# A change to a kernel

A Trainium2 kernel in raw Bass. Each change is traced through the code before it is run; then its result is given, and at the end why.

## The inputs

From the reference program:

~~~python
kernel_name = 'mk_adj_resnorm_d4_adj_r2_b1f5b5'
~~~

The reference program's inputs, by name, type and shape:

~~~text
x: float32 [128, 128, 128]
adj: float32 [128, 128, 128]
nodemask: float32 [128, 128]
L0_gnn_W: float32 [128, 128]
L0_gnn_bias: float32 [128]
L0_gnn_prelu_a: float32 []
L1_gnn_weight: float32 [128, 128]
L1_gnn_bias: float32 [128]
L2_gnn_weight: float32 [5, 128, 128]
L2_gnn_w_ih: float32 [384, 128]
L2_gnn_w_hh: float32 [384, 128]
L2_gnn_b_ih: float32 [384]
L2_gnn_b_hh: float32 [384]
L3_gnn_W1: float32 [5, 128, 256]
L3_gnn_b1: float32 [5, 256]
L3_gnn_W2: float32 [5, 256, 128]
L3_gnn_b2: float32 [5, 128]
L3_gnn_fusion_w: float32 [5]
~~~

## The kernel

This version passes the check below. Parts that the changes do not touch are left out, as marked.

~~~python
from contextlib import ExitStack
import concourse.bass as bass
from concourse import mybir
ALU = mybir.AluOpType
ACT = mybir.ActivationFunctionType
F32 = mybir.dt.float32
F32R = mybir.dt.float32r
F16 = mybir.dt.float16
AX_X = mybir.AxisListType.X
P = 128
EPS = 1e-5
RUNS = [[(0, 25)], [(0, 9)], [(0, 1), (9, 6)], [(6, 3), (12, 3)], [(3, 3), (9, 3)]]
SIZES = [sum(n for _, n in runs) for runs in RUNS]
OFFS = [sum(SIZES[:g]) for g in range(len(SIZES))]
SLOTS = sum(SIZES)
NODES = SIZES[0]
NG = len(RUNS)
SQ = [n * n for n in SIZES]
SQ_OFFS = [sum(SQ[:g]) for g in range(NG)]
def graph_stack_kernel(nc, x, adj, nodemask, w0, bias0, prelu_a, w1, bias1, gw, w_ih, w_hh,
                       b_ih, b_hh, l3_w1, l3_b1, l3_w2, l3_b2, fusion_w, out):
    B, N, D = x.shape
    L = gw.shape[0]
    G4 = 4
    STEPS_A = B // G4
    ITERS = B // (2 * G4)
    GC = 16
    STEPS_C = B // GC
    PAIRS = GC // 2
    ON_POOL = 8
    ON_ACT = GC - ON_POOL
    GATE = 3 * D
    HC = l3_w1.shape[2] // P
    CS = GC * SLOTS
    SMALL = 6 + NG + NG * HC
    assert N == P and D == P
    an_dram = nc.dram_tensor("an_dram", (B, sum(SQ)), F32, kind="Internal").ap()
    adj_nm = adj.rearrange("s n m -> n s m")
    x_nm = x.rearrange("s n d -> n s d")
    out_nm = out.rearrange("s n d -> n s d")
    ctx = ExitStack()
    with ctx:
        def sem(name):
            return ctx.enter_context(nc.semaphore(name))
        def sb(name, shape, dt=F32, scope=ctx):
            return scope.enter_context(nc.sbuf_tensor(name, shape, dt))
        x2 = sb("x2", [P, B * D])
# ... lines 48 to 56 left out
        nbn = sb("nbn", [P, 1])
# ... lines 58 to 70 left out
        psum = ctx.enter_context(nc.psum_tensor("psum", [P, 8 * 512], F32))
        bank = [psum[:, i * 512:(i + 1) * 512] for i in range(8)]
# ... lines 73 to 86 left out
        ADJ = [sb(f"adj{i}", [P, G4 * N], scope=sa) for i in range(4)]
        X0 = [sb(f"x0_{i}", [P, G4 * D], scope=sa) for i in range(4)]
        ADJT = [sb(f"adjT{i}", [P, G4 * N], scope=sa) for i in range(4)]
# ... lines 90 to 92 left out
        U = sb("u", [P, G4 * D], scope=sa)
        V = sb("v", [P, G4 * D], scope=sa)
# ... lines 95 to 101 left out
        VE0, VE1 = (sb(f"ve{i}", [P, G4], scope=sa) for i in range(2))
        RS0 = [sb(f"rs0_{i}", [P, G4], scope=sa) for i in range(2)]
        RS1 = [sb(f"rs1_{i}", [P, G4], scope=sa) for i in range(2)]
        sa.close()
        m2 = sb("m2", [P, B // 2 * 2 * SLOTS])
        n2 = sb("n2", [P, B // 2 * 2 * SLOTS])
        sbb = ExitStack()
        ADJR = [sb(f"adjr{s}", [P, G4 * N], scope=sbb) for s in range(2)]
        A16 = [sb(f"a16_{s}", [P, G4 * N], F16, scope=sbb) for s in range(2)]
        X2S = [sb(f"x2s{s}", [P, G4 * D], scope=sbb) for s in range(2)]
        HT = [sb(f"ht{s}", [P, G4 * N], scope=sbb) for s in range(2)]
        HT_HI = [sb(f"hth{s}", [P, G4 * N], F32R, scope=sbb) for s in range(2)]
        HT_LO = [sb(f"htl{s}", [P, G4 * N], F32R, scope=sbb) for s in range(2)]
        PT_HI = [sb(f"pth{s}", [P, G4 * N], F32R, scope=sbb) for s in range(2)]
        PT_LO = [sb(f"ptl{s}", [P, G4 * N], F32R, scope=sbb) for s in range(2)]
        HN_HI = [sb(f"hnh{s}", [P, G4 * D], F16, scope=sbb) for s in range(2)]
        HN_LO = [sb(f"hnl{s}", [P, G4 * D], F16, scope=sbb) for s in range(2)]
        RT = [sb(f"rt{s}", [P, G4 * N], scope=sbb) for s in range(2)]
        ZW = [sb(f"zw{s}", [P, G4 * N], scope=sbb) for s in range(2)]
        ZH = [sb(f"zh{s}", [P, G4 * N], scope=sbb) for s in range(2)]
        YB = [sb(f"yb{s}", [P, G4 * D], scope=sbb) for s in range(2)]
        STB = [sb(f"stb{s}", [P, G4 * 6], scope=sbb) for s in range(2)]
        MVB = [sb(f"mvb{s}", [P, G4 * 2], scope=sbb) for s in range(2)]
        VEB = [sb(f"veb{s}", [P, G4], scope=sbb) for s in range(2)]
        RSB = [sb(f"rsb{s}", [P, G4], scope=sbb) for s in range(2)]
        sbb.close()
        X3S = sb("x3s", [P, PAIRS * D])
        SP_T = sb("sp_t", [P, CS])
        HID = [sb(f"hid{c}", [P, CS]) for c in range(HC)]
        TT = sb("tt", [P, CS])
        TN = sb("tn", [P, PAIRS * P])
        OT = sb("ot", [P, CS])
        YO = sb("yo", [P, 2 * GC * D])
        STC = sb("stc", [P, GC * 6])
        MVC = sb("mvc", [P, 2 * GC * 2])
        VEC = sb("vec", [P, GC])
        RSC = sb("rsc", [P, 2 * GC])
        NMC = sb("nmc", [P, 2 * GC])
# ... lines 140 to 155 left out
        l3_ld = sem("l3_ld")
# ... lines 157 to 167 left out
        def sem2(name):
            return [sem(f"{name}{s}") for s in range(2)]
        b_ldx, b_lda, b_a16 = sem2("b_ldx"), sem2("b_lda"), sem2("b_a16")
        b_t0, b_h0 = sem2("b_t0"), sem2("b_h0")
        b_hnh, b_hnl, b_hth, b_htl = sem2("b_hnh"), sem2("b_hnl"), sem2("b_hth"), sem2("b_htl")
        b_at, b_ph, b_pl = sem2("b_at"), sem2("b_ph"), sem2("b_pl")
        b_R, b_I, b_Z = sem2("b_R"), sem2("b_I"), sem2("b_Z")
        b_r, b_t1, b_t2, b_z, b_n = sem2("b_r"), sem2("b_t1"), sem2("b_t2"), sem2("b_z"), sem2("b_n")
        b_zh, b_hn, b_q, b_h, b_tp = sem2("b_zh"), sem2("b_hn"), sem2("b_q"), sem2("b_h"), sem2("b_tp")
        b_ye, b_ym = sem2("b_ye"), sem2("b_ym")
        b_y, b_bs, b_mv, b_ve, b_rs, b_x3 = (sem2("b_y"), sem2("b_bs"), sem2("b_mv"), sem2("b_ve"),
                                             sem2("b_rs"), sem2("b_x3"))
        c_ldx, c_s, c_st = sem("c_ldx"), sem("c_s"), sem("c_st")
        c_h = [sem(f"c_h{c}") for c in range(HC)]
        c_rh = [sem(f"c_rh{c}") for c in range(HC)]
        c_t, c_tt, c_tts, c_n, c_tn = sem("c_t"), sem("c_tt"), sem("c_tts"), sem("c_n"), sem("c_tn")
        c_nm = sem("c_nm")
        c_yoh = sem("c_yoh")
        c_dev = sem("c_dev")
# ... lines 187 to 191 left out
        def steps_a(role):
            last_lag = 4
            total = STEPS_A + last_lag
            def peeled(k):
                role(k, k % 4, lambda lag: 0 <= k - lag < STEPS_A)
            return peeled, total
        def run_a(eng, role):
            peeled, total = steps_a(role)
            for k in range(4):
                peeled(k)
            with eng.Fori(1, STEPS_A // 4) as j:
                for m in range(4):
                    role(j * 4 + m, m, lambda lag: True)
            for k in range(STEPS_A, total):
                peeled(k)
        items = [(s, l) for l in range(L) for s in range(2)]
        W = G4 * N // 2
        lo_half, hi_half = slice(0, W), slice(W, 2 * W)
        def run_b(eng, half_step):
            n = len(items)
            def item(i, it):
                at = it + i // n
                if isinstance(at, int) and not 0 <= at < ITERS:
                    return None
                return (*items[i % n], at)
            def half(j, it):
                tails = [t if t and t[1] == L - 1 else None for t in (item(j - d, it) for d in (1, 3, 5))]
                half_step(item(j, it), item(j - 1, it), item(j + 1, it), tails)
            def body(it):
                for j in range(n):
                    half(j, it)
            half(-1, 0)
            body(0)
            with eng.Fori(1, ITERS - 1) as it:
                body(it)
            body(ITERS - 1)
            for j in range(5):
                half(n + j, ITERS - 1)
        def run_c(eng, step):
            for k in range(4):
                step(k, k % 2, lambda lag: k - lag >= 0)
            with eng.Fori(2, STEPS_C // 2) as j:
                for m in range(2):
                    step(j * 2 + m, m, lambda lag: True)
            for k in range(STEPS_C, STEPS_C + 3):
                step(k, k % 2, lambda lag: k - lag < STEPS_C)
        def wait_apart(eng, signal, value):
            eng.wait_ge(w_ident, 2)
            eng.wait_ge(signal, value)
        def slots(t, g):
            return t.rearrange("p (s c) -> p s c", c=SLOTS)[:, :, OFFS[g]:OFFS[g] + SIZES[g]]
        def slots2(lo, g):
            two = psum[:, lo * 512:(lo + 2) * 512].rearrange("p (b x) -> p b x", b=2)[:, :, 0:GC // 2 * SLOTS]
            return two.rearrange("p b (s c) -> p b s c", c=SLOTS)[:, :, :, OFFS[g]:OFFS[g] + SIZES[g]]
        def by_group(lo, g):
            c = GC * (OFFS[g] - NODES) if g else 0
            return bank[lo + (g > 0)][:, c:c + GC * SIZES[g]]
        def grp(t, g):
            return t[:, GC * OFFS[g]:GC * (OFFS[g] + SIZES[g])]
        def per_graph(ap, g):
            return ap.rearrange("p (s n) -> p s n", n=SIZES[g])
        def cols(t, i):
            return t[:, i * P:(i + 1) * P]
        def bc4(t):
            return t[:, :].unsqueeze(1).to_broadcast([P, G4, D])
        def v4(t):
            return t.rearrange("p (s d) -> p s d", s=G4)
        @block.sync
        def _(sp):
# ... lines 261 to 276 left out
            def load_a(k, m, has):
                if not has(0):
                    return
                if not (isinstance(k, int) and k < 4):
                    sp.wait_ge(a_w0, k - 3)
                sp.dma_start(v4(ADJ[m][:, :]), adj_nm[:, bass.ds(k * G4, G4), :]).then_inc(a_ld[m], 16)
                sp.dma_start(v4(X0[m][:, :]), x_nm[:, bass.ds(k * G4, G4), :]).then_inc(a_ld[m], 16)
            for k in range(4):
                load_a(k, k, lambda lag: True)
            sp.dma_start(adj25[:, :].rearrange("s (i j) -> s i j", i=NODES),
                         adj[:, 0:NODES, 0:NODES]).then_inc(w_ld_a25, 16)
            sp.dma_start(fw[:, :], fusion_w.partition_broadcast(P)).then_inc(w_ld_fw, 16)
            sp.dma_start(v1[:, :].rearrange("p (g e) -> p g e", g=NG),
# ... lines 290 to 295 left out
            def load_b(s, it):
                if not (isinstance(it, int) and it == 0):
                    sp.wait_ge(b_t0[s], it)
                    sp.wait_ge(b_hnl[s], L * it - (L - 1))
                    sp.wait_ge(b_a16[s], it)
                q = it * 2 + s
                sp.dma_start(X2S[s][:, :], x2[:, bass.ds(q * G4 * D, G4 * D)]).then_inc(b_ldx[s], 16)
                sp.dma_start(v4(ADJR[s][:, :]), adj_nm[:, bass.ds(q * G4, G4), :]).then_inc(b_lda[s], 16)
            sp.wait_ge(w_v, W_AN)
            sp.dma_start(an_dram, anT[:, :]).then_inc(an_st, 16)
# ... lines 306 to 314 left out
            for g in range(NG):
                at = 0
                for m0, cnt in RUNS[g]:
                    for par in range(2):
                        r, c = par * NODES + m0, par * SLOTS + OFFS[g]
                        sp.dma_start(m2v[r:r + cnt, :, c:c + SIZES[g]], an[g][at:at + cnt, par:B:2, :])\
                          .then_inc(l3_ld, 16)
                    at += cnt
                for par in range(2):
                    r = par * SLOTS + OFFS[g]
                    sp.dma_start(n2v[r:r + SIZES[g], :, r:r + SIZES[g]], an[g][:, par:B:2, :])\
                      .then_inc(l3_ld, 16)
            with sp.Fori(1, ITERS) as it:
                for s in range(2):
                    load_b(s, it)
            def step_c(k, m, has):
                if has(0):
                    if isinstance(k, int) and k == 0:
                        for s in range(2):
                            sp.wait_ge(b_x3[s], ITERS * G4)
                    else:
                        sp.wait_ge(c_s, k)
                    xv = x2[0:NODES, bass.ds(k * GC * D, GC * D)].rearrange("p (i t d) -> p i t d", t=2, d=D)
                    for par in range(2):
                        sp.dma_start(X3S[par * NODES:(par + 1) * NODES, :].rearrange("p (i d) -> p i d", d=D),
                                     xv[:, :, par, :]).then_inc(c_ldx, 16)
                if has(3):
                    sp.wait_ge(c_yoh, 2 * (k - 2))
                    sp.wait_ge(c_yop, k - 2)
                    h = (m + 1) % 2
                    sp.dma_start(out_nm[:, bass.ds((k - 3) * GC, GC), :],
                                 YO[:, h * GC * D:(h + 1) * GC * D].rearrange("p (s d) -> p s d", s=GC))\
                      .then_inc(c_out[h], 16)
            run_c(sp, step_c)
            for i in range(2):
                sp.wait_ge(c_out[i], 16 * (STEPS_C // 2))
        @block.gpsimd
        def _(pool):
            nc.gpsimd.memset(ident[:, :], 0.0).then_inc(w_ident, 1)
            pool.wait_ge(w_ident, 1)
# ... lines 355 to 362 left out
            def rstd(mv, ve, rs, n, s_mv, at, s_ve, s_rs):
                pool.wait_ge(s_mv, at)
                nc.gpsimd.tensor_tensor(ve[:, :], mv.rearrange("p (s t) -> p s t", t=2)[:, :, 1],
                                        eps[:, 0:n], ALU.add).then_inc(s_ve, 1)
                pool.wait_ge(s_ve, at)
                nc.gpsimd.tensor_tensor(rs, ve[:, :], half[:, 0:n], ALU.pow).then_inc(s_rs, 1)
            def step_a(k, m, has):
# ... lines 370 to 373 left out
                if has(2):
                    pool.wait_ge(a_x1, k - 1)
                    nc.gpsimd.tensor_tensor(v4(X1B[m % 2][:, :]), v4(X1[(m - 2) % 4][:, :]),
                                            bc4(bias1_bc), ALU.add).then_inc(a_x1b, 1)
                if has(3):
                    rstd(MV1[(m - 3) % 2][:, :], VE1, RS1[(m - 3) % 2][:, :], G4, a_mv1, k - 2, a_ve1, a_rs1)
# ... lines 380 to 384 left out
            for h in range(2):
                w = B // 2 * SLOTS
                nc.gpsimd.memset(n2[:, h * w:(h + 1) * w], 0.0).then_inc(n2_zero, 1)
                nc.gpsimd.memset(m2[:, h * w:(h + 1) * w], 0.0).then_inc(n2_zero, 1)
            def half_b(cur, prev, nxt, tails):
                if prev:
                    s, l, it = prev
                    n1 = it * L + l + 1
                    pool.wait_ge(b_z[s], n1)
                    nc.gpsimd.tensor_tensor(ZH[s][:, :], ZW[s][:, :], HT[s][:, :], ALU.mult)\
                      .then_inc(b_zh[s], 1)
                if nxt:
                    s, l, it = nxt
                    n1 = it * L + l + 1
                    pool.wait_ge(b_hth[s], n1)
                    if l == 0:
                        pool.wait_ge(b_h0[s], it + 1)
                    nc.gpsimd.tensor_tensor(HT_LO[s][:, :], HT[s][:, :], HT_HI[s][:, :].bitcast(F32),
                                            ALU.subtract).then_inc(b_htl[s], 1)
                if tails[0]:
                    s, l, it = tails[0]
                    q = it * 2 + s
                    wait_apart(pool, b_ye[s], it + 1)
                    nc.gpsimd.tensor_tensor(v4(YB[s][:, :]), v4(YB[s][:, :]),
                                            maskT[:, bass.ds(q * G4, G4)].unsqueeze(2).to_broadcast([P, G4, D]),
                                            ALU.mult).then_inc(b_ym[s], 1)
                    wait_apart(pool, b_ym[s], it + 1)
                    nc.gpsimd.tensor_tensor(YB[s][:, :], YB[s][:, :], x2[:, bass.ds(q * G4 * D, G4 * D)],
                                            ALU.add).then_inc(b_y[s], 1)
                if tails[1]:
                    s, l, it = tails[1]
                    rstd(MVB[s][:, :], VEB[s], RSB[s][:, :], G4, b_mv[s], it + 1, b_ve[s], b_rs[s])
            run_b(pool, half_b)
            def step_c(k, m, has):
                if has(3):
                    wait_apart(pool, c_rs, k - 2)
                    if has(5):
                        wait_apart(pool, c_out[(m + 1) % 2], (k - 3 - (m + 1) % 2) * 8)
                    c0, c1 = (m + 1) % 2 * GC + ON_ACT, (m + 1) % 2 * GC + GC
                    yo = YO[:, c0 * D:c1 * D].rearrange("p (s d) -> p s d", d=D)
                    nc.gpsimd.tensor_tensor(
                        yo, x2[:, bass.ds(((k - 3) * GC + ON_ACT) * D, ON_POOL * D)].rearrange("p (s d) -> p s d", d=D),
                        MVC[:, 2 * c0:2 * c1:2].unsqueeze(2).to_broadcast([P, ON_POOL, D]),
                        ALU.subtract).then_inc(c_dev, 1)
                    pool.wait_ge(c_dev, k - 2)
                    nc.gpsimd.tensor_tensor(yo, yo, RSC[:, c0:c1].unsqueeze(2).to_broadcast([P, ON_POOL, D]),
                                            ALU.mult).then_inc(c_yop, 1)
                if has(2) and has(4):
                    wait_apart(pool, c_yop, k - 3)
                    pool.wait_ge(c_yoh, 2 * (k - 3))
                if has(2):
                    rstd(MVC[:, m * GC * 2:(m + 1) * GC * 2], VEC, RSC[:, m * GC:(m + 1) * GC], GC,
                         c_mv, k - 1, c_ve, c_rs)
            run_c(pool, step_c)
        @block.scalar
        def _(act):
# ... lines 441 to 474 left out
            def split_x(s, it):
                act.wait_ge(b_ldx[s], 16 * it + 16)
                if not (isinstance(it, int) and it == 0):
                    act.wait_ge(b_at[s], it * L)
                nc.scalar.activation(HN_HI[s][:, :], X2S[s][:, :], ACT.Copy).then_inc(b_hnh[s], 1)
            def half_b(cur, prev, nxt, tails):
                if cur:
                    s, l, it = cur
                    act.wait_ge(b_at[s], it * L + l + 1)
                    nc.scalar.activation(PT_HI[s][:, :], bank[4 * s + 3][:, :], ACT.Copy)\
                      .then_inc(b_ph[s], 1)
                if prev:
                    s, l, it = prev
                    act.wait_ge(b_t2[s], 2 * (it * L + l + 1))
                    nc.scalar.activation(RT[s][:, hi_half], RT[s][:, hi_half], ACT.Tanh, bias=nbn[:, 0:1], scale=-1.0)\
                      .then_inc(b_n[s], 1)
                if nxt and nxt[1] == 0:
                    split_x(nxt[0], nxt[2])
                if cur:
                    s, l, it = cur
                    act.wait_ge(b_R[s], it * L + l + 1)
                    for part in (lo_half, hi_half):
                        nc.scalar.activation(RT[s][:, part], bank[4 * s + 0][:, part], ACT.Sigmoid,
                                             bias=brz[:, 0:1]).then_inc(b_r[s], 1)
                if nxt:
                    s, l, it = nxt
                    if l == 0:
                        act.wait_ge(b_t0[s], it + 1)
                        nc.scalar.activation(HT_HI[s][:, :], bank[4 * s + 2][:, :], ACT.Copy)\
                          .then_inc(b_hth[s], 1)
                    else:
                        act.wait_ge(b_h[s], 2 * (it * L + l))
                        nc.scalar.activation(HT_HI[s][:, :], HT[s][:, :], ACT.Copy).then_inc(b_hth[s], 1)
                if tails[0]:
                    s, l, it = tails[0]
                    act.wait_ge(b_tp[s], it * L + L)
                    nc.scalar.activation(YB[s][:, :], bank[4 * s + 0][:, :], ACT.Copy).then_inc(b_ye[s], 1)
                elif nxt and nxt[1] > 0:
                    s, l, it = nxt
                    act.wait_ge(b_tp[s], it * L + l)
                    nc.scalar.activation(HN_HI[s][:, :], bank[4 * s + 0][:, :], ACT.Copy)\
                      .then_inc(b_hnh[s], 1)
                if cur:
                    s, l, it = cur
                    n1 = it * L + l + 1
                    act.wait_ge(b_t2[s], 2 * n1 - 1)
                    nc.scalar.activation(RT[s][:, lo_half], RT[s][:, lo_half], ACT.Tanh, bias=nbn[:, 0:1], scale=-1.0)\
                      .then_inc(b_n[s], 1)
                    act.wait_ge(b_Z[s], n1)
                    nc.scalar.activation(ZW[s][:, :], bank[4 * s + 1][:, :], ACT.Sigmoid,
                                         bias=brz[:, 1:2]).then_inc(b_z[s], 1)
            act.wait_ge(w_v, W_BRZ)
            act.wait_ge(a_x2, STEPS_A)
            run_b(act, half_b)
            def apply_c(k, m, some):
                h = (m + 1) % 2
                for i in some:
                    c = h * GC + i
                    last = nc.scalar.activation(YO[:, c * D:(c + 1) * D],
                                                x2[:, bass.ds(((k - 3) * GC + i) * D, D)],
                                                ACT.Identity, bias=NMC[:, c:c + 1], scale=RSC[:, c:c + 1])
                last.then_inc(c_yoh, 1)
            def step_c(k, m, has):
                if has(1):
                    act.wait_ge(c_n, k)
                    nc.scalar.activation(TN[0:2 * SLOTS, :], psum[0:2 * SLOTS, 6 * 512:8 * 512], ACT.Copy)\
                      .then_inc(c_tn, 1)
                if has(0):
                    act.wait_ge(c_s, k + 1)
                    nc.scalar.activation(SP_T[:, :].rearrange("p (b x) -> p b x", b=2),
                                         psum[:, 0:2 * 512].rearrange("p (b x) -> p b x", b=2)[:, :, 0:CS // 2],
                                         ACT.Copy).then_inc(c_st, 1)
                if has(1):
                    act.wait_ge(c_o, k)
                    for g in range(NG):
                        nc.scalar.activation(slots(OT[:, :], g).rearrange("p (b s) c -> p b s c", b=2),
                                             slots2(6, g), ACT.Relu,
                                             bias=nwb2[:, g:g + 1], scale=nw[:, g:g + 1]).then_inc(c_ro, 1)
                if has(3):
                    wait_apart(act, c_nm, k - 2)
                    if has(5):
                        wait_apart(act, c_out[(m + 1) % 2], (k - 3 - (m + 1) % 2) * 8)
                    apply_c(k, m, range(ON_ACT // 2))
                if has(0):
                    act.wait_ge(c_h[0], k + 1)
                    for g in range(NG):
                        nc.scalar.activation(grp(HID[0], g), by_group(2, g), ACT.Relu,
                                             bias=b1T[:, g * HC:g * HC + 1]).then_inc(c_rh[0], 1)
                    act.wait_ge(c_t, k + 1)
                    nc.scalar.activation(slots(TT[:, :], 0), per_graph(by_group(0, 0), 0), ACT.Copy)\
                      .then_inc(c_tt, 1)
                if has(3):
                    apply_c(k, m, range(ON_ACT // 2, ON_ACT))
            for s in range(2):
                act.wait_ge(b_x3[s], ITERS * G4)
            run_c(act, step_c)
        @block.vector
        def _(dve):
            def norm(tile, st, mv, n, s_in, at, s_bs, s_mv):
                wait_apart(dve, s_in, at)
                for i in range(n):
                    last = nc.vector.bn_stats(st[:, 6 * i:6 * i + 6], tile[:, i * D:(i + 1) * D])
                last.then_inc(s_bs, 1)
                wait_apart(dve, s_bs, at)
                for i in range(n):
                    last = nc.vector.bn_aggr(mv[:, 2 * i:2 * i + 2], st[:, 6 * i:6 * i + 6])
                last.then_inc(s_mv, 1)
            def apply(dst, tile, mv, rs, n, s_rs, at, s_out):
                dve.wait_ge(s_rs, at)
                for i in range(n):
                    last = nc.vector.tensor_scalar(dst(i), tile[:, i * D:(i + 1) * D], mv[:, 2 * i:2 * i + 1],
                                                   rs[:, i:i + 1], ALU.subtract, ALU.mult)
                last.then_inc(s_out, 1)
# ... lines 588 to 596 left out
            def link(ins):
                count[0] += 1
                ins.then_inc(w_v, 1)
                dve.wait_ge(w_v, count[0])
# ... lines 601 to 681 left out
            def apply_some(tail, first_graph):
                s, l, it = tail
                wait_apart(dve, b_rs[s], it + 1)
                for i in range(first_graph, first_graph + G4 // 2):
                    nc.vector.tensor_scalar(x2[:, bass.ds(((it * 2 + s) * G4 + i) * D, D)], cols(YB[s], i),
                                            MVB[s][:, 2 * i:2 * i + 1], RSB[s][:, i:i + 1],
                                            ALU.subtract, ALU.mult).then_inc(b_x3[s], 1)
            def split_x(s, it):
                dve.wait_ge(b_lda[s], 16 * it + 16)
                nc.vector.tensor_scalar(A16[s][:, :], ADJR[s][:, :], 0.0, None, ALU.not_equal)\
                  .then_inc(b_a16[s], 1)
                dve.wait_ge(b_hnh[s], it * L + 1)
                nc.vector.tensor_tensor(HN_LO[s][:, :], X2S[s][:, :], HN_HI[s][:, :], ALU.subtract)\
                  .then_inc(b_hnl[s], 1)
            def gate_n(s, part, at):
                dve.wait_ge(b_r[s], at)
                nc.vector.scalar_tensor_tensor(RT[s][:, part], bank[4 * s + 2][:, part], bhh[:, 2:3],
                                               RT[s][:, part], ALU.add, ALU.mult).then_inc(b_t1[s], 1)
                dve.wait_ge(b_t1[s], at)
                nc.vector.tensor_tensor(RT[s][:, part], bank[4 * s + 3][:, part], RT[s][:, part], ALU.add)\
                  .then_inc(b_t2[s], 1)
            def blend(s, part, at):
                dve.wait_ge(b_n[s], at)
                nc.vector.scalar_tensor_tensor(RT[s][:, part], ZW[s][:, part], 1.0, RT[s][:, part],
                                               ALU.subtract, ALU.mult).then_inc(b_q[s], 1)
            def half_b(cur, prev, nxt, tails):
                if nxt and not cur:
                    split_x(nxt[0], nxt[2])
                if cur:
                    s, l, it = cur
                    n1 = it * L + l + 1
                    if l == 0:
                        dve.wait_ge(b_hth[s], n1)
                        if not (isinstance(it, int) and it == 0):
                            dve.wait_ge(b_tp[s], it * L)
                        nc.vector.tensor_copy(HT[s][:, :], bank[4 * s + 2][:, :]).then_inc(b_h0[s], 1)
                    else:
                        dve.wait_ge(b_hnh[s], n1)
                        nc.vector.tensor_tensor(HN_LO[s][:, :], bank[4 * s + 0][:, :], HN_HI[s][:, :],
                                                ALU.subtract).then_inc(b_hnl[s], 1)
                if prev:
                    s, l, it = prev
                    n1 = it * L + l + 1
                    gate_n(s, hi_half, 2 * n1)
                    dve.wait_ge(b_z[s], n1)
                    blend(s, lo_half, 2 * n1 - 1)
                if tails[2]:
                    apply_some(tails[2], 0)
                if cur:
                    s, l, it = cur
                    n1 = it * L + l + 1
                    dve.wait_ge(b_ph[s], n1)
                    nc.vector.tensor_tensor(PT_LO[s][:, :], bank[4 * s + 3][:, :],
                                            PT_HI[s][:, :].bitcast(F32), ALU.subtract).then_inc(b_pl[s], 1)
                if prev:
                    s, l, it = prev
                    n1 = it * L + l + 1
                    blend(s, hi_half, 2 * n1)
                    dve.wait_ge(b_zh[s], n1)
                    for part, at in ((lo_half, 2 * n1 - 1), (hi_half, 2 * n1)):
                        dve.wait_ge(b_q[s], at)
                        nc.vector.tensor_tensor(HT[s][:, part], RT[s][:, part], ZH[s][:, part], ALU.add)\
                          .then_inc(b_h[s], 1)
                if nxt and cur and nxt[1] == 0:
                    split_x(nxt[0], nxt[2])
                if tails[1]:
                    s, l, it = tails[1]
                    wait_apart(dve, b_y[s], it + 1)
                    for i in range(G4):
                        last = nc.vector.bn_stats(STB[s][:, 6 * i:6 * i + 6], cols(YB[s], i))
                    last.then_inc(b_bs[s], 1)
                if cur:
                    s, l, it = cur
                    n1 = it * L + l + 1
                    dve.wait_ge(b_hn[s], n1)
                    dve.wait_ge(b_I[s], n1)
                    gate_n(s, lo_half, 2 * n1 - 1)
                if tails[1]:
                    s, l, it = tails[1]
                    wait_apart(dve, b_bs[s], it + 1)
                    for i in range(G4):
                        last = nc.vector.bn_aggr(MVB[s][:, 2 * i:2 * i + 2], STB[s][:, 6 * i:6 * i + 6])
                    last.then_inc(b_mv[s], 1)
                if tails[2]:
                    apply_some(tails[2], G4 // 2)
            run_b(dve, half_b)
            def step_c(k, m, has):
                if has(2):
                    dve.wait_ge(c_f, k - 1)
                    if has(4):
                        dve.wait_ge(c_yop, k - 3)
                    for h in range(2):
                        w = GC // 2 * D
                        xs = x2[0:NODES, bass.ds(((k - 2) * 2 + h) * w, w)]
                        nc.vector.tensor_tensor(xs, psum[0:NODES, 2 * 512 + h * w:2 * 512 + (h + 1) * w], xs, ALU.add)\
                          .then_inc(c_x, 1)
                    wait_apart(dve, c_x, 2 * (k - 1))
                    for i in range(GC):
                        last = nc.vector.bn_stats(STC[:, 6 * i:6 * i + 6],
                                                  x2[:, bass.ds(((k - 2) * GC + i) * D, D)])
                    last.then_inc(c_bs, 1)
                    wait_apart(dve, c_bs, k - 1)
                    for i in range(GC):
                        last = nc.vector.bn_aggr(MVC[:, (m * GC + i) * 2:(m * GC + i) * 2 + 2],
                                                 STC[:, 6 * i:6 * i + 6])
                    last.then_inc(c_mv, 1)
                if has(1):
                    ov = OT[:, :].rearrange("p (s c) -> p s c", c=SLOTS)
                    dve.wait_ge(c_ro, NG * k)
                    done = 0
                    for g in range(1, NG):
                        at = OFFS[g]
                        for n0, cnt in RUNS[g]:
                            if done:
                                dve.wait_ge(c_add, (k - 1) * ADDS + done)
                            nc.vector.tensor_tensor(ov[:, :, n0:n0 + cnt], ov[:, :, n0:n0 + cnt],
                                                    ov[:, :, at:at + cnt], ALU.add).then_inc(c_add, 1)
                            at += cnt
                            done += 1
                if has(0):
                    dve.wait_ge(c_h[1], k + 1)
                    for g in range(NG):
                        nc.vector.tensor_scalar(grp(HID[1], g), by_group(4, g),
                                                b1T[:, g * HC + 1:g * HC + 2], 0.0, ALU.add, ALU.max)\
                          .then_inc(c_rh[1], 1)
                    dve.wait_ge(c_t, k + 1)
                    for g in range(1, NG):
                        last = nc.vector.tensor_copy(slots(TT[:, :], g), per_graph(by_group(0, g), g))
                    last.then_inc(c_tts, 1)
                if has(2):
                    dve.wait_ge(c_rs, k - 1)
                    nc.vector.scalar_tensor_tensor(NMC[:, m * GC:(m + 1) * GC],
                                                   MVC[:, m * GC * 2:(m + 1) * GC * 2:2], -1.0,
                                                   RSC[:, m * GC:(m + 1) * GC], ALU.mult, ALU.mult)\
                      .then_inc(c_nm, 1)
            run_c(dve, step_c)
        @block.tensor
        def _(pe):
# ... lines 820 to 837 left out
            def four(dst, lhs, rhs, signal):
                for i in range(G4):
                    last = mm(cols(dst, i), lhs(i), rhs(i), start=True, stop=True)
                last.then_inc(signal, 1)
# ... lines 842 to 861 left out
                    four(bank[2], lambda i: cols(YT0, i), lambda i: w0_sb[:, :], a_z0)
                if has(2):
                    pe.wait_ge(a_x1, k - 1)
                    mp = (m - 2) % 4
                    four(bank[3], lambda i: cols(X1[mp], i), lambda i: cols(ADJT[mp], i), a_y1)
            run_a(pe, step_a)
            def hi_passes(dst, w_h, w_l, col, h, start):
                mm(dst[:, :], w_h[:, col:col + P], h[:, :], start=start, stop=False)
                mm(dst[:, :], w_l[:, col:col + P], h[:, :], start=False, stop=False)
            def lo_pass(dst, w_h, col, lo, stop):
                return mm(dst[:, :], w_h[:, col:col + P], lo[:, :], start=False, stop=stop)
            def start(s, it):
                pe.wait_ge(b_ldx[s], 16 * it + 16)
                if not (isinstance(it, int) and it == 0):
                    pe.wait_ge(b_t1[s], 2 * L * it)
                for i in range(G4):
                    last = nc.tensor.transpose(cols(bank[4 * s + 2], i), cols(X2S[s], i), ident[:, :])
                last.then_inc(b_t0[s], 1)
            def half_b(cur, prev, nxt, tails):
                if nxt and not cur:
                    start(nxt[0], nxt[2])
                if cur:
                    s, l, it = cur
                    n1 = it * L + l + 1
                    g = l * GATE
                    b_r0, b_z1, b_n2, b_m3 = bank[4 * s:4 * s + 4]
                    if l == 0:
                        pe.wait_ge(b_a16[s], it + 1)
                    pe.wait_ge(b_hnh[s], n1)
                    if not (l == 0 and isinstance(it, int) and it == 0):
                        pe.wait_ge(b_t2[s], 2 * (it * L + l))
                    for i in range(G4):
                        mm(cols(b_m3, i), cols(HN_HI[s], i), cols(A16[s], i), start=i == 0, stop=False,
                           skip_group_check=True)
                    pe.wait_ge(b_hth[s], n1)
                    if l == 0:
                        pe.wait_ge(b_h0[s], it + 1)
                    hi_passes(b_n2, wh_hi, wh_lo, 2 * P, HT_HI[s], True)
                    pe.wait_ge(b_hnl[s], n1)
                    for i in range(G4):
                        last = mm(cols(b_m3, i), cols(HN_LO[s], i), cols(A16[s], i), start=False, stop=i == G4 - 1,
                                  skip_group_check=True)
                    last.then_inc(b_at[s], 1)
                    hi_passes(b_z1, wh_hi, wh_lo, P, HT_HI[s], True)
                    if l == 0 and not (isinstance(it, int) and it == 0):
                        pe.wait_ge(b_ye[s], it)
                    hi_passes(b_r0, wh_hi, wh_lo, 0, HT_HI[s], True)
                    pe.wait_ge(b_htl[s], n1)
                    lo_pass(b_r0, wh_hi, 0, HT_LO[s], False)
                    pe.wait_ge(b_ph[s], n1)
                    hi_passes(b_r0, wx_hi, wx_lo, g, PT_HI[s], False)
                    pe.wait_ge(b_pl[s], n1)
                    lo_pass(b_r0, wx_hi, g, PT_LO[s], True).then_inc(b_R[s], 1)
                    hi_passes(b_m3, wx_hi, wx_lo, g + 2 * P, PT_HI[s], True)
                    lo_pass(b_m3, wx_hi, g + 2 * P, PT_LO[s], True).then_inc(b_I[s], 1)
                    lo_pass(b_n2, wh_hi, 2 * P, HT_LO[s], True).then_inc(b_hn[s], 1)
                if nxt and cur and nxt[1] == 0:
                    start(nxt[0], nxt[2])
                if prev:
                    s, l, it = prev
                    n1 = it * L + l + 1
                    pe.wait_ge(b_r[s], 2 * n1)
                    for i in range(G4):
                        if i % 2 == 0:
                            pe.wait_ge(b_h[s], 2 * n1 - 1 + i // 2)
                        last = nc.tensor.transpose(cols(bank[4 * s], i), cols(HT[s], i), ident[:, :])
                    last.then_inc(b_tp[s], 1)
                if cur:
                    s, l, it = cur
                    hi_passes(b_z1, wx_hi, wx_lo, g + P, PT_HI[s], False)
                    lo_pass(b_z1, wh_hi, P, HT_LO[s], False)
                    lo_pass(b_z1, wx_hi, g + P, PT_LO[s], True).then_inc(b_Z[s], 1)
            pe.wait_ge(a_x2, STEPS_A)
            run_b(pe, half_b)
            W2 = 2 * SLOTS
            def step_c(k, m, has):
                if has(2):
                    pe.wait_ge(c_add, (k - 1) * ADDS)
                    for i in range(GC):
                        last = nc.tensor.transpose(psum[0:NODES, 2 * 512 + i * P:2 * 512 + (i + 1) * P],
                                                   OT[:, i * SLOTS:i * SLOTS + NODES], ident[:, :])
                    last.then_inc(c_f, 1)
                if has(1):
                    pe.wait_ge(c_tt, k)
                    pe.wait_ge(c_tts, k)
                    for i in range(PAIRS):
                        last = nc.tensor.transpose(psum[0:W2, 6 * 512 + i * P:6 * 512 + (i + 1) * P],
                                                   TT[:, i * W2:(i + 1) * W2], ident[:, :])
                    last.then_inc(c_n, 1)
                if has(0):
                    pe.wait_ge(c_ldx, 32 * k + 32)
                    for i in range(PAIRS):
                        c = i % (PAIRS // 2) * W2
                        last = mm(bank[i // (PAIRS // 2)][:, c:c + W2], X3S[0:2 * NODES, i * D:(i + 1) * D],
                                  m2[0:2 * NODES, bass.ds((k * PAIRS + i) * W2, W2)], start=True, stop=True)
                    last.then_inc(c_s, 1)
                if has(1):
                    pe.wait_ge(c_tn, k)
                    for i in range(PAIRS):
                        c = i % (PAIRS // 2) * W2
                        last = mm(bank[6 + i // (PAIRS // 2)][:, c:c + W2], TN[0:W2, i * P:(i + 1) * P],
                                  n2[0:W2, bass.ds(((k - 1) * PAIRS + i) * W2, W2)], start=True, stop=True)
                    last.then_inc(c_o, 1)
                if has(0):
                    pe.wait_ge(c_st, k + 1)
                    if has(2):
                        pe.wait_ge(c_x, 2 * (k - 1))
                    for c in range(HC):
                        for g in range(NG):
                            last = mm(by_group(2 + 2 * c, g), v1[:, (g * HC + c) * P:(g * HC + c + 1) * P],
                                      slots(SP_T[:, :], g), start=True, stop=True)
                        last.then_inc(c_h[c], 1)
                    for g in range(NG):
                        for c in range(HC):
                            pe.wait_ge(c_rh[c], NG * k + g + 1)
                            last = mm(by_group(0, g), v2[:, (g * HC + c) * P:(g * HC + c + 1) * P],
                                      grp(HID[c], g), start=c == 0, stop=c == HC - 1)
                    last.then_inc(c_t, 1)
            pe.wait_ge(l3_ld, 16 * L3_LOADS)
            for s in range(2):
                pe.wait_ge(b_x3[s], ITERS * G4)
            run_c(pe, step_c)
W_BRZ, W_FMX, W_DEG, W_AN, W_ALL = 2, 4, 9, 13, 16
ADDS = sum(len(r) for r in RUNS[1:])
L3_LOADS = 2 * sum(len(r) for r in RUNS) + 2 * NG
_INS = ['x', 'adj', 'nodemask', 'L0_gnn_W', 'L0_gnn_bias', 'L0_gnn_prelu_a', 'L1_gnn_weight', 'L1_gnn_bias',
        'L2_gnn_weight', 'L2_gnn_w_ih', 'L2_gnn_w_hh', 'L2_gnn_b_ih', 'L2_gnn_b_hh', 'L3_gnn_W1', 'L3_gnn_b1',
        'L3_gnn_W2', 'L3_gnn_b2', 'L3_gnn_fusion_w']
def kernel(**inputs):
# ... lines 991 to 996 left out
    for name in _INS:
# ... lines 998 to 1001 left out
        args.append(nc.dram_tensor(f"in_{name}_dram", a.shape, _mybir.dt.from_np(a.dtype), kind="ExternalInput").ap())
    shape = tuple(inputs['x'].shape)
    args.append(nc.dram_tensor("out_0_dram", shape, _mybir.dt.float32, kind="ExternalOutput").ap())
# ... lines 1005 to 1008 left out
~~~

## The check

Each version is built for the chip and then run in the instruction-level simulator with its race detector on. The run must end, and the outputs must be finite and agree with the reference within bounds. A version can fail by a data race, a semaphore race, a deadlock, NaN or inf, wrong values, a read of memory that it has not written, or a refusal by the build. The simulator fills memory that was never written with NaN and refuses most reads of bytes that still belong to an earlier tile. The race detector takes semaphore waits and drains, with what follows from them, as order. Queue order serves between TensorE's matmuls and transposes, except in the row-tile case below; on another engine it does not order a compute instruction's write after an earlier compute instruction's read, whatever the distance. It also counts as data races, when nothing orders them, two engines on one PSUM bank and 32-partition quadrant, reads included; two matmuls from different row tiles of one tiling mode into one bank and quadrant; and two Pool instructions in which different Q7 cores both read or both write the same 16 partitions, the cores being counted from each operand's start partition. A wait on an engine's compute instruction covers its earlier compute instructions. Most reads of SBUF or PSUM bytes last written under another tensor's name are refused, padding included.

## Change 1, to the kernel above

~~~diff
--- before.py
+++ after.py
@@ -105,10 +105,19 @@
         sa.close()
         m2 = sb("m2", [P, B // 2 * 2 * SLOTS])
         n2 = sb("n2", [P, B // 2 * 2 * SLOTS])
+        x2s_pair = sb("x2s", [P, 2 * G4 * D])
+        adjr_pair = sb("adjr", [P, 2 * G4 * N])
+        X2S = [x2s_pair[:, s * G4 * D:(s + 1) * G4 * D] for s in range(2)]
+        ADJR = [adjr_pair[:, s * G4 * N:(s + 1) * G4 * N] for s in range(2)]
+        X3S = [x2s_pair[:, :], adjr_pair[:, :]]
+        assert PAIRS * D == 2 * G4 * D and N == D
+        YB = [sb(f"yb{s}", [P, G4 * D]) for s in range(2)]
+        STB = [sb(f"stb{s}", [P, G4 * 6]) for s in range(2)]
+        MVB = [sb(f"mvb{s}", [P, G4 * 2]) for s in range(2)]
+        VEB = [sb(f"veb{s}", [P, G4]) for s in range(2)]
+        RSB = [sb(f"rsb{s}", [P, G4]) for s in range(2)]
         sbb = ExitStack()
-        ADJR = [sb(f"adjr{s}", [P, G4 * N], scope=sbb) for s in range(2)]
         A16 = [sb(f"a16_{s}", [P, G4 * N], F16, scope=sbb) for s in range(2)]
-        X2S = [sb(f"x2s{s}", [P, G4 * D], scope=sbb) for s in range(2)]
         HT = [sb(f"ht{s}", [P, G4 * N], scope=sbb) for s in range(2)]
         HT_HI = [sb(f"hth{s}", [P, G4 * N], F32R, scope=sbb) for s in range(2)]
         HT_LO = [sb(f"htl{s}", [P, G4 * N], F32R, scope=sbb) for s in range(2)]
@@ -119,13 +128,7 @@
         RT = [sb(f"rt{s}", [P, G4 * N], scope=sbb) for s in range(2)]
         ZW = [sb(f"zw{s}", [P, G4 * N], scope=sbb) for s in range(2)]
         ZH = [sb(f"zh{s}", [P, G4 * N], scope=sbb) for s in range(2)]
-        YB = [sb(f"yb{s}", [P, G4 * D], scope=sbb) for s in range(2)]
-        STB = [sb(f"stb{s}", [P, G4 * 6], scope=sbb) for s in range(2)]
-        MVB = [sb(f"mvb{s}", [P, G4 * 2], scope=sbb) for s in range(2)]
-        VEB = [sb(f"veb{s}", [P, G4], scope=sbb) for s in range(2)]
-        RSB = [sb(f"rsb{s}", [P, G4], scope=sbb) for s in range(2)]
         sbb.close()
-        X3S = sb("x3s", [P, PAIRS * D])
         SP_T = sb("sp_t", [P, CS])
         HID = [sb(f"hid{c}", [P, CS]) for c in range(HC)]
         TT = sb("tt", [P, CS])
@@ -177,7 +180,8 @@
         b_ye, b_ym = sem2("b_ye"), sem2("b_ym")
         b_y, b_bs, b_mv, b_ve, b_rs, b_x3 = (sem2("b_y"), sem2("b_bs"), sem2("b_mv"), sem2("b_ve"),
                                              sem2("b_rs"), sem2("b_x3"))
-        c_ldx, c_s, c_st = sem("c_ldx"), sem("c_s"), sem("c_st")
+        c_ldx = [sem(f"c_ldx{i}") for i in range(2)]
+        c_s, c_st = sem("c_s"), sem("c_st")
         c_h = [sem(f"c_h{c}") for c in range(HC)]
         c_rh = [sem(f"c_rh{c}") for c in range(HC)]
         c_t, c_tt, c_tts, c_n, c_tn = sem("c_t"), sem("c_tt"), sem("c_tts"), sem("c_n"), sem("c_tn")
@@ -207,6 +211,8 @@
         items = [(s, l) for l in range(L) for s in range(2)]
         W = G4 * N // 2
         lo_half, hi_half = slice(0, W), slice(W, 2 * W)
+        def blend_bank(s, part):
+            return bank[4 * s + (0 if part is lo_half else 2)][:, part]
         def run_b(eng, half_step):
             n = len(items)
             def item(i, it):
@@ -327,25 +333,31 @@
             with sp.Fori(1, ITERS) as it:
                 for s in range(2):
                     load_b(s, it)
-            def step_c(k, m, has):
-                if has(0):
-                    if isinstance(k, int) and k == 0:
-                        for s in range(2):
-                            sp.wait_ge(b_x3[s], ITERS * G4)
-                    else:
-                        sp.wait_ge(c_s, k)
-                    xv = x2[0:NODES, bass.ds(k * GC * D, GC * D)].rearrange("p (i t d) -> p i t d", t=2, d=D)
-                    for par in range(2):
-                        sp.dma_start(X3S[par * NODES:(par + 1) * NODES, :].rearrange("p (i d) -> p i d", d=D),
-                                     xv[:, :, par, :]).then_inc(c_ldx, 16)
-                if has(3):
+            def load_c(k):
+                for s in range(2):
+                    sp.wait_ge(b_x3[s], (k + 1) * G4 * GC // (2 * G4))
+                xv = x2[0:NODES, k * GC * D:(k + 1) * GC * D].rearrange("p (i t d) -> p i t d", t=2, d=D)
+                for par in range(2):
+                    sp.dma_start(X3S[k % 2][par * NODES:(par + 1) * NODES, :].rearrange("p (i d) -> p i d", d=D),
+                                 xv[:, :, par, :]).then_inc(c_ldx[k % 2], 16)
+            for s in range(2):
+                sp.wait_ge(b_t0[s], ITERS)
+                sp.wait_ge(b_hnl[s], L * (ITERS - 1) + 1)
+            load_c(0)
+            for s in range(2):
+                sp.wait_ge(b_a16[s], ITERS)
+            load_c(1)
+            for k in range(STEPS_C + 3):
+                if k + 2 < STEPS_C:
+                    sp.wait_ge(c_s, k + 1)
+                    load_c(k + 2)
+                if k >= 3:
                     sp.wait_ge(c_yoh, 2 * (k - 2))
                     sp.wait_ge(c_yop, k - 2)
-                    h = (m + 1) % 2
-                    sp.dma_start(out_nm[:, bass.ds((k - 3) * GC, GC), :],
+                    h = (k + 1) % 2
+                    sp.dma_start(out_nm[:, (k - 3) * GC:(k - 2) * GC, :],
                                  YO[:, h * GC * D:(h + 1) * GC * D].rearrange("p (s d) -> p s d", s=GC))\
                       .then_inc(c_out[h], 16)
-            run_c(sp, step_c)
             for i in range(2):
                 sp.wait_ge(c_out[i], 16 * (STEPS_C // 2))
         @block.gpsimd
@@ -486,7 +498,7 @@
                 if prev:
                     s, l, it = prev
                     act.wait_ge(b_t2[s], 2 * (it * L + l + 1))
-                    nc.scalar.activation(RT[s][:, hi_half], RT[s][:, hi_half], ACT.Tanh, bias=nbn[:, 0:1], scale=-1.0)\
+                    nc.scalar.activation(blend_bank(s, hi_half), RT[s][:, hi_half], ACT.Tanh, bias=nbn[:, 0:1], scale=-1.0)\
                       .then_inc(b_n[s], 1)
                 if nxt and nxt[1] == 0:
                     split_x(nxt[0], nxt[2])
@@ -518,7 +530,7 @@
                     s, l, it = cur
                     n1 = it * L + l + 1
                     act.wait_ge(b_t2[s], 2 * n1 - 1)
-                    nc.scalar.activation(RT[s][:, lo_half], RT[s][:, lo_half], ACT.Tanh, bias=nbn[:, 0:1], scale=-1.0)\
+                    nc.scalar.activation(blend_bank(s, lo_half), RT[s][:, lo_half], ACT.Tanh, bias=nbn[:, 0:1], scale=-1.0)\
                       .then_inc(b_n[s], 1)
                     act.wait_ge(b_Z[s], n1)
                     nc.scalar.activation(ZW[s][:, :], bank[4 * s + 1][:, :], ACT.Sigmoid,
@@ -566,7 +578,7 @@
                 if has(3):
                     apply_c(k, m, range(ON_ACT // 2, ON_ACT))
             for s in range(2):
-                act.wait_ge(b_x3[s], ITERS * G4)
+                act.wait_ge(b_tp[s], ITERS * L)
             run_c(act, step_c)
         @block.vector
         def _(dve):
@@ -702,7 +714,8 @@
                   .then_inc(b_t2[s], 1)
             def blend(s, part, at):
                 dve.wait_ge(b_n[s], at)
-                nc.vector.scalar_tensor_tensor(RT[s][:, part], ZW[s][:, part], 1.0, RT[s][:, part],
+                n = blend_bank(s, part)
+                nc.vector.scalar_tensor_tensor(n, ZW[s][:, part], 1.0, n,
                                                ALU.subtract, ALU.mult).then_inc(b_q[s], 1)
             def half_b(cur, prev, nxt, tails):
                 if nxt and not cur:
@@ -740,7 +753,7 @@
                     dve.wait_ge(b_zh[s], n1)
                     for part, at in ((lo_half, 2 * n1 - 1), (hi_half, 2 * n1)):
                         dve.wait_ge(b_q[s], at)
-                        nc.vector.tensor_tensor(HT[s][:, part], RT[s][:, part], ZH[s][:, part], ALU.add)\
+                        nc.vector.tensor_tensor(HT[s][:, part], blend_bank(s, part), ZH[s][:, part], ALU.add)\
                           .then_inc(b_h[s], 1)
                 if nxt and cur and nxt[1] == 0:
                     split_x(nxt[0], nxt[2])
@@ -865,6 +878,14 @@
                     mp = (m - 2) % 4
                     four(bank[3], lambda i: cols(X1[mp], i), lambda i: cols(ADJT[mp], i), a_y1)
             run_a(pe, step_a)
+            W2 = 2 * SLOTS
+            def support(k, m):
+                pe.wait_ge(c_ldx[m], 16 * (k - m) + 32)
+                for i in range(PAIRS):
+                    c = i % (PAIRS // 2) * W2
+                    last = mm(bank[i // (PAIRS // 2)][:, c:c + W2], X3S[m][0:2 * NODES, i * D:(i + 1) * D],
+                              m2[0:2 * NODES, bass.ds((k * PAIRS + i) * W2, W2)], start=True, stop=True)
+                last.then_inc(c_s, 1)
             def hi_passes(dst, w_h, w_l, col, h, start):
                 mm(dst[:, :], w_h[:, col:col + P], h[:, :], start=start, stop=False)
                 mm(dst[:, :], w_l[:, col:col + P], h[:, :], start=False, stop=False)
@@ -873,7 +894,7 @@
             def start(s, it):
                 pe.wait_ge(b_ldx[s], 16 * it + 16)
                 if not (isinstance(it, int) and it == 0):
-                    pe.wait_ge(b_t1[s], 2 * L * it)
+                    pe.wait_ge(b_h[s], 2 * L * it)
                 for i in range(G4):
                     last = nc.tensor.transpose(cols(bank[4 * s + 2], i), cols(X2S[s], i), ident[:, :])
                 last.then_inc(b_t0[s], 1)
@@ -915,17 +936,22 @@
                     hi_passes(b_m3, wx_hi, wx_lo, g + 2 * P, PT_HI[s], True)
                     lo_pass(b_m3, wx_hi, g + 2 * P, PT_LO[s], True).then_inc(b_I[s], 1)
                     lo_pass(b_n2, wh_hi, 2 * P, HT_LO[s], True).then_inc(b_hn[s], 1)
-                if nxt and cur and nxt[1] == 0:
-                    start(nxt[0], nxt[2])
                 if prev:
                     s, l, it = prev
                     n1 = it * L + l + 1
+                    if not cur:
+                        pe.wait_ge(l3_ld, 16 * L3_LOADS)
+                        pe.wait_ge(b_ye[0], ITERS)
+                        pe.wait_ge(b_z[0], ITERS * L)
+                        support(0, 0)
                     pe.wait_ge(b_r[s], 2 * n1)
                     for i in range(G4):
                         if i % 2 == 0:
                             pe.wait_ge(b_h[s], 2 * n1 - 1 + i // 2)
                         last = nc.tensor.transpose(cols(bank[4 * s], i), cols(HT[s], i), ident[:, :])
                     last.then_inc(b_tp[s], 1)
+                if nxt and cur and nxt[1] == 0:
+                    start(nxt[0], nxt[2])
                 if cur:
                     s, l, it = cur
                     hi_passes(b_z1, wx_hi, wx_lo, g + P, PT_HI[s], False)
@@ -933,7 +959,6 @@
                     lo_pass(b_z1, wx_hi, g + P, PT_LO[s], True).then_inc(b_Z[s], 1)
             pe.wait_ge(a_x2, STEPS_A)
             run_b(pe, half_b)
-            W2 = 2 * SLOTS
             def step_c(k, m, has):
                 if has(2):
                     pe.wait_ge(c_add, (k - 1) * ADDS)
@@ -944,17 +969,15 @@
                 if has(1):
                     pe.wait_ge(c_tt, k)
                     pe.wait_ge(c_tts, k)
+                    if not has(2):
+                        pe.wait_ge(b_h[1], 2 * ITERS * L)
+                        pe.wait_ge(b_t2[1], 2 * ITERS * L)
                     for i in range(PAIRS):
                         last = nc.tensor.transpose(psum[0:W2, 6 * 512 + i * P:6 * 512 + (i + 1) * P],
                                                    TT[:, i * W2:(i + 1) * W2], ident[:, :])
                     last.then_inc(c_n, 1)
-                if has(0):
-                    pe.wait_ge(c_ldx, 32 * k + 32)
-                    for i in range(PAIRS):
-                        c = i % (PAIRS // 2) * W2
-                        last = mm(bank[i // (PAIRS // 2)][:, c:c + W2], X3S[0:2 * NODES, i * D:(i + 1) * D],
-                                  m2[0:2 * NODES, bass.ds((k * PAIRS + i) * W2, W2)], start=True, stop=True)
-                    last.then_inc(c_s, 1)
+                if has(0) and has(1):
+                    support(k, m)
                 if has(1):
                     pe.wait_ge(c_tn, k)
                     for i in range(PAIRS):
@@ -964,6 +987,11 @@
                     last.then_inc(c_o, 1)
                 if has(0):
                     pe.wait_ge(c_st, k + 1)
+                    if not has(1):
+                        pe.wait_ge(b_h[0], 2 * ITERS * L)
+                        pe.wait_ge(b_t2[0], 2 * ITERS * L)
+                        pe.wait_ge(b_ye[1], ITERS)
+                        pe.wait_ge(b_z[1], ITERS * L)
                     if has(2):
                         pe.wait_ge(c_x, 2 * (k - 1))
                     for c in range(HC):
@@ -977,9 +1005,6 @@
                             last = mm(by_group(0, g), v2[:, (g * HC + c) * P:(g * HC + c + 1) * P],
                                       grp(HID[c], g), start=c == 0, stop=c == HC - 1)
                     last.then_inc(c_t, 1)
-            pe.wait_ge(l3_ld, 16 * L3_LOADS)
-            for s in range(2):
-                pe.wait_ge(b_x3[s], ITERS * G4)
             run_c(pe, step_c)
 W_BRZ, W_FMX, W_DEG, W_AN, W_ALL = 2, 4, 9, 13, 16
 ADDS = sum(len(r) for r in RUNS[1:])
~~~

### Trace

1. Hunks in order.
   - Allocation: `x2s_pair` and `adjr_pair` become permanent, with X2S/ADJR as halves and X3S as the two pairs. YB, STB, MVB, VEB, RSB leave `sbb`.
   - Semaphores: `c_ldx` becomes two.
   - `blend_bank`: lo half in bank 4s, hi half in bank 4s+2.
   - SP: `load_c` runs two steps ahead, unrolled.
   - ACT: both Tanh write PSUM; the entry to phase C waits on `b_tp`.
   - DVE: `blend` and the HT add use PSUM.
   - PE: `support` is factored out, with step 0 inside run_b; `start` waits on `b_h` and moves after the transposes; new waits enter step_c and the entry waits go.

2. Space and legality. Four-graph F32 buffers take 2048 B. Before, `sbb` held about 50 KiB. Now about 12.3 KiB is permanent and 38,912 B stays in `sbb`, so the peak is the same. Phase C loses x3s (4096 B). `scalar_tensor_tensor(n, ZW, 1.0, n)` has one PSUM tensor input and F32 output. The HT add reads one PSUM and one SBUF operand. ACT writes F32 to PSUM. All are legal. Callers pass the objects `lo_half` and `hi_half`, so `part is lo_half` selects correctly.

3. Can the lo Tanh overwrite R in bank 4s too soon? The lo Sigmoid gives b_r = 2n1-1, DVE waits for it, then t1 and t2, and ACT waits `b_t2 >= 2n1-1`. The hi Sigmoid reads other columns on the same engine. PE finished the bank at `b_R`. No DVE access touches bank 4s until the blend, which waits `b_n >= 2n1-1`. Closed.

4. Hi Tanh in bank 4s+2. DVE's t1 reads hi before t2 = 2n1, which ACT awaits. PE's last write there signalled `b_hn`, which DVE awaited before gate_n lo. DVE next touches that bank in blend hi after `b_n >= 2n1`. The increments are lo then hi on ACT, so the counts match.

5. PE transposes into bank 4s for i = 0,1 after `b_h >= 2n1-1`, while DVE may still read hi. That read is in bank 4s+2, so there is no bank conflict. Columns 2,3 wait for 2n1.

6. Next PE write of bank 4s+2: for l > 0 it follows `b_hth`, and ACT's copy waited `b_h >= 2(it*L+l)`, so both adds are done. For l = 0 it is `start`, now `b_h >= 2*L*it`. Closed. RT is rewritten by the next Sigmoid: Tanh read it → b_n → blend → b_h → PE → b_R → Sigmoid. The write after read on ACT is ordered by semaphores.

7. Does the moved `start` deadlock? Half n-1: cur (1,L-1), prev (0,L-1), nxt (0,0,it+1). PE needs `b_h[0]`. DVE needs the hi Tanh (early in ACT's half), `b_ph` of cur (PE's `b_at` is already issued), and `b_zh`, first in Pool's half. None needs the new `b_t0`. ACT then waits `b_t0`, and after it `b_tp`; PE issues these in the opposite order but blocks on neither. Half 0 has the same form for s = 1. At it = 0 there is no prev and no wait.

8. `load_c(0)` overwrites X2S. Readers: PE transposes (`b_t0 >= ITERS`), DVE HN_LO (`b_hnl >= L(ITERS-1)+1`, the l=0 item), and ACT HN_HI, which DVE awaited through `b_hnh`. `load_c(1)` overwrites ADJR, whose reader is A16 (`b_a16 >= ITERS`). Both names stay one tensor, so there is no foreign-name read.

9. x2 data: step k needs 16 graphs, two iterations for each s at four increments each, so 8(k+1). The code gives `(k+1)*4*16/8` = 8(k+1). Later loads: k=2 waits `c_s >= 1`, after support 0 read X3S[0]; k=3 waits 2. PE values: k=0 gives 32, k=1 gives 32, k=2 gives 64, k=3 gives 64; every load adds 32 to its own semaphore. No partial count of a later load can meet these, since load k+2 follows `c_s >= k+1`.

10. Support 0 in run_b: `if not cur` with prev happens only at half n, prev (1,L-1). Banks 0 and 1 are written. Bank 0 readers: ACT's YB copy (`b_ye[0] >= ITERS`, made in half n-1) and DVE adds (`b_h[0]`, awaited before the previous transposes). Bank 1: `b_z[0]`. Does it hang? SP's load 0 needs `b_t0`, `b_hnl` and early `b_x3` only, and the l3 loads precede run_b's later loads on SP. Nothing needs the last `b_tp[1]`.

11. PE step 0: `has(0) and has(1)` skips a second support. Banks 2–5 follow. Bank 2 needs `b_h[0]`, bank 3 `b_t2[0]`, bank 4 `b_ye[1]` and the `b_h[1]` already awaited, bank 5 `b_z[1]`. Step 1 writes banks 6,7 after `b_h[1]` and `b_t2[1]`. Its support follows `c_tt` and `c_tts`, which release banks 0,1. The branches `not has(2)` and `not has(1)` do not trigger in the tail: at k=STEPS_C has(2) holds and has(0) does not.

12. Aliasing of phase C with `sbb`, with ACT entering after `b_tp` only. Taking HC = 2, as the two HID paths imply, CS = 848 and each row is 3392 B. SP_T [0,3392) lies on A16 and HT0; HID0 reaches 6784 over HT1 and HTH0. PE's reads end by `b_tp`. Pool's ZH read leads through b_zh and b_h to it, and HT_LO through `b_htl`. HID1 and TT follow c_h/c_t, over HTH and HTL. TN and OT lie on HTL, PTH and PTL, whose DVE and Pool accesses PE awaited.

13. YO [21056,37440) lies on HN, RT, ZW and ZH. ACT writes it after `c_nm` and Pool after `c_rs`, both after all of DVE's phase B. STC on ZH1 is written by DVE after `c_f`, a chain through PE's `b_h` wait. Unfinished tails use YB, STB, MVB, VEB and RSB, which are now permanent. C buffers end near 38,400 B, inside 38,912, and the permanent ones are allocated before `sbb`, so none overlaps them.

14. SP's unrolled loop: k=3 waits `c_s >= 4` before storing step 0. PE step 3 needs load 3, issued at k=1, and no store. ACT's first `c_out` wait above 0 is in step 5, and k=4 needs only `c_s >= 5` from step 4, load 4 issued at k=2. No cycle.

15. Left out: the phase A tiles and the lines around the first `load_b`, where the new addresses of X2S and ADJR might meet `sa` buffers beyond n2. The printed lines do not decide it, and the region's extent is the same as before.

16. Weighing: no fault was found. The riskiest accesses are the hi blend in bank 4s+2, closed by `pe.wait_ge(b_h[s], 2 * L * it)`, and support 0 in bank 0, closed by `pe.wait_ge(b_ye[0], ITERS)`. The forecast is a pass, with the remaining doubt in the hidden phase A lines.

Verdict before the run: it passes the check (chance of passing: 83 in 100).

### Result

The version passed the check. It also gave the right result on a Trainium2 chip.

## Why change 1 passed

A near version failed with a data race:

~~~text
PsumBankConflict: PSUM bank conflict (core 0): DVE READ(psum) and the earlier Activation WRITE(psum) both use PSUM bank 2, partitions 0-31, and nothing orders them: the earlier instruction is Activation instruction #244 and engine DVE is only synchronized with Activation instructions through #243.
Prior Instruction I-1082 : ACT Activation wait:S[b_t20]>=1 out=[dt.float32@psum_set+1024:[[4096, 128], [1, 256]]] in=[dt.float32@rt0_set:[[512, 128], [1, 256]], dt.float32@nbn_set:[[1, 128], [1, 1]], -1, 0] func=ActivationFunctionType.Tanh  update:S[b_n0]++1
[cut]
~~~

From that version to this one:

~~~diff
--- before.py
+++ after.py
@@ -212,4 +212,6 @@
         W = G4 * N // 2
         lo_half, hi_half = slice(0, W), slice(W, 2 * W)
+        def blend_bank(s, part):
+            return bank[4 * s + (0 if part is lo_half else 2)][:, part]
         def run_b(eng, half_step):
             n = len(items)
@@ -497,5 +499,5 @@
                     s, l, it = prev
                     act.wait_ge(b_t2[s], 2 * (it * L + l + 1))
-                    nc.scalar.activation(bank[4 * s + 2][:, hi_half], RT[s][:, hi_half], ACT.Tanh, bias=nbn[:, 0:1], scale=-1.0)\
+                    nc.scalar.activation(blend_bank(s, hi_half), RT[s][:, hi_half], ACT.Tanh, bias=nbn[:, 0:1], scale=-1.0)\
                       .then_inc(b_n[s], 1)
                 if nxt and nxt[1] == 0:
@@ -529,5 +531,5 @@
                     n1 = it * L + l + 1
                     act.wait_ge(b_t2[s], 2 * n1 - 1)
-                    nc.scalar.activation(bank[4 * s + 2][:, lo_half], RT[s][:, lo_half], ACT.Tanh, bias=nbn[:, 0:1], scale=-1.0)\
+                    nc.scalar.activation(blend_bank(s, lo_half), RT[s][:, lo_half], ACT.Tanh, bias=nbn[:, 0:1], scale=-1.0)\
                       .then_inc(b_n[s], 1)
                     act.wait_ge(b_Z[s], n1)
@@ -713,5 +715,5 @@
             def blend(s, part, at):
                 dve.wait_ge(b_n[s], at)
-                n = bank[4 * s + 2][:, part]
+                n = blend_bank(s, part)
                 nc.vector.scalar_tensor_tensor(n, ZW[s][:, part], 1.0, n,
                                                ALU.subtract, ALU.mult).then_inc(b_q[s], 1)
@@ -752,5 +754,5 @@
                     for part, at in ((lo_half, 2 * n1 - 1), (hi_half, 2 * n1)):
                         dve.wait_ge(b_q[s], at)
-                        nc.vector.tensor_tensor(HT[s][:, part], bank[4 * s + 2][:, part], ZH[s][:, part], ALU.add)\
+                        nc.vector.tensor_tensor(HT[s][:, part], blend_bank(s, part), ZH[s][:, part], ALU.add)\
                           .then_inc(b_h[s], 1)
                 if nxt and cur and nxt[1] == 0:
~~~

The riskiest place is the two Tanh outputs in PSUM. The low half's Tanh waits only `b_t2[s] >= 2 * n1 - 1`, while DVE goes on to `gate_n(s, hi_half, 2 * n1)`, which waits for `b_r` and reads `bank[4 * s + 2]`. Nothing orders that read with the low Tanh. The line that keeps them apart is `return bank[4 * s + (0 if part is lo_half else 2)][:, part]`: the low Tanh writes bank 4s, which DVE next reads in `blend`, after `b_n`. The high Tanh writes bank 4s+2, but only after `b_t2` reaches `2 * n1`, so both gates have left it. `blend` of the low half may overlap that Tanh, in another bank.

In the near version the low Tanh wrote `bank[4 * s + 2]`. The message shows I-1082, after `S[b_t20]>=1`, writing from element 1024 for 256 columns: the low half of bank 2. DVE was synchronized only through Activation #243, not #244. The DVE read is not printed; it is likely the high half's gate read.

The deciding rule, in the message and in the Trainium skill's PSUM page, is that two engines on one bank and quadrant need an order, even at different columns. That page reports real collisions on trn2. This version's chip run was right; the near version's chip behaviour is not run.

The trace in hindsight. Steps 3 and 4 decided it: the low Tanh meets no DVE access in bank 4s before the blend, and the high Tanh follows both gates. Step 10 is false in "Nothing needs the last `b_tp[1]`": ACT waits for it in `act.wait_ge(b_tp[s], it * L + L)` for the last tail and again before `run_c`; support 0 does not depend on either. Step 13 is false in "YO [21056,37440) lies on HN, RT, ZW and ZH": PTL1 ends at 22528, so YO covers its last 1472 B too. Step 14 is too narrow in "k=4 needs only `c_s >= 5` from step 4": SP's k=4 pass also waits `c_yoh >= 4` and `c_yop >= 2`, which ACT and Pool raise in their step 4, where the wait on `c_out` is only for 0, so there is still no cycle. Step 15 rested on left-out lines, and step 12 took HC = 2 from the two HID paths. The pass leaves no race or foreign-name read in the simulated run from either.

To carry over. When an intermediate moves into PSUM on an engine pair that works in halves, check each write against the other engine's accesses to the whole bank and quadrant, since disjoint columns do not separate them.
